# A change to a kernel

A Trainium2 kernel in raw Bass. Each change is traced through the code before it is run; then its result is given, and at the end why.

## The inputs

The reference program's inputs, by name, type and shape:

~~~text
x: float32 [4, 512, 128]
ctx_1024: float32 [4, 77, 128]
mask_Bx1xSxS2_if1: int32 [4, 1, 512, 77]
mask_1x1xSxS2_if1: int32 [1, 1, 512, 77]
g_xattn: float32 [2]
g_ffn: float32 [2]
L0_xattn_Wq: float32 [128, 128]
L0_xattn_bq: float32 [128]
L0_xattn_Wk: float32 [128, 128]
L0_xattn_bk: float32 [128]
L0_xattn_Wv: float32 [128, 128]
L0_xattn_bv: float32 [128]
L0_xattn_Wo: float32 [128, 128]
L0_xattn_bo: float32 [128]
L0_ffn_gate_w: float32 [8, 128]
L0_ffn_up_w: float32 [8, 128, 128]
L0_ffn_up_b: float32 [8, 128]
L0_ffn_down_w: float32 [8, 128, 128]
L0_ffn_down_b: float32 [8, 128]
L0_ffn_sh_up_w: float32 [128, 128]
L0_ffn_sh_up_b: float32 [128]
L0_ffn_sh_down_w: float32 [128, 128]
L0_ffn_sh_down_b: float32 [128]
L1_xattn_w_q: float32 [128, 128]
L1_xattn_w_k: float32 [128, 128]
L1_xattn_w_v: float32 [128, 128]
L1_xattn_w_o: float32 [128, 128]
L1_ffn_ln1_weight: float32 [128]
L1_ffn_ln1_bias: float32 [128]
L1_ffn_ln2_weight: float32 [128]
L1_ffn_ln2_bias: float32 [128]
L1_ffn_qkv_weight: float32 [256, 128]
L1_ffn_proj_weight: float32 [128, 128]
L1_ffn_router_weight: float32 [128, 8]
L1_ffn_moe_w1: float32 [8, 128, 512]
L1_ffn_moe_w2: float32 [8, 512, 128]
~~~

## The kernel

This version passes the check below. Parts that the changes do not touch are left out, as marked.

~~~python
import concourse.bass as bass
from concourse import mybir
from contextlib import ExitStack
B, S, D, P = 4, 512, 128, 128
TPB = S // P
NT = B * TPB
H, DK, KEYS = 16, 8, 77
HK = H * KEYS
HG = 4
NKC = 3
CR = -(-4 * KEYS // NKC)
CSTART = [0, CR, 4 * KEYS - CR]
NCH = HG * NKC
GROUPS = [(0, 6), (6, 6), (12, 4)]
NA = 2 * B
E = 8
CAP = -(-(B * S * 2 * 5) // (E * 4))
XT_TILES = CAP // P
FC = 4
KV = 8
BANK = 512
SCALE = float(DK) ** -0.5
FAR = float(4 * E * CAP)
def shape_constants():
    import numpy as np
    p = np.arange(P)
    d = np.arange(D)
    vmask = np.zeros((P, NKC, D))
    for i, c0 in enumerate(CSTART):
        new = p + c0 >= (CSTART[i - 1] + CR if i else 0)
        vmask[:, i, :] = ((p[:, None] + c0) // KEYS == d // DK % 4) & new[:, None] & (p < CR)[:, None]
    parts = {
        "ident": np.eye(P),
        "hmask": (p[:, None] // DK == np.arange(H)) * SCALE,
        "vmask": vmask.reshape(P, NKC * D),
        "dest": 2 * (P * np.arange(NT)[None, :, None] + p[:, None, None]) + np.arange(2),
        "iota": np.broadcast_to(np.arange(E), (P, E)),
        "before": p[:, None] < p,
        "ones": np.ones((P, P)),
    }
    at, start = {}, 0
    parts["dest"] = parts["dest"].reshape(P, 2 * NT)
    for k, a in parts.items():
        at[k] = (start, start + a.shape[1])
        start += a.shape[1]
    return np.ascontiguousarray(np.concatenate(list(parts.values()), 1).astype(np.float32)), at
def gated_layers_kernel(nc, x, ctx_t, mask_b, mask_1, consts, at, sq, gate, up_w, down_w, cols, rows_b,
                        down_rows, gates, qkv_t, router, moe_w1, moe_w2, out):
    f32, bf16, i32, u32 = mybir.dt.float32, mybir.dt.bfloat16, mybir.dt.int32, mybir.dt.uint32
    ALU, ACT, AX = mybir.AluOpType, mybir.ActivationFunctionType, mybir.AxisListType
    ds = bass.ds
    SLOTS = range(B + 7)
    NU = E + 1
    def chunks_of(k, p):
        tau, j = divmod(3 * TPB * k + p - 4, 3)
        if tau < 0 or tau >= TPB * NA or p in (4, 5):
            return []
        return [(tau, i) for i in ((0, 1, 2) if p == 6 else (j,))]
    U0 = 3
    def mix(k):
        return k - 2 if 0 <= k - 2 < B else None
    def inner(k):
        return k - 6 if 0 <= k - 6 < B else None
    def tail(k):
        return k - 7 if 0 <= k - 7 < B else None
    def done(k):
        return k - 1 if 1 <= k <= NA else None
    def coming(k):
        return k + 1 if k + 1 < NA else None
    TAKER = dict(flipA="A", flipM="A", proj="V", gate="V", flipQ="A", prep="V", qkva="A", qkvb="A", flipX="A",
                 flipC="A", router="V", flipP="A", rank="V", out="V", q="A")
    def places(k):
        at = dict(flipA=0, flipM=0, proj=1, gate=1, flipQ=2, prep=3, qkva=3, qkvb=4, flipX=4, flipC=5, router=5,
                  flipP=6, rank=6, out=8, q=9,
                  num=4, den=5, zstats=0, xq=1, hidden=1, xl=2, attended=6, iscores=6, iexp=7, rin=5, rout=7, resid=8,
                  ivals=9, norm=10)
        if k == NA:
            at.update(qkvb=6, flipX=7, out=7, router=8, rank=9, iscores=7, iexp=8, rin=9, rout=10, ivals=9, resid=7, norm=8)
        if k == NA + 1:
            at.update(flipX=5, router=6, rank=7, iscores=5, iexp=5, rin=6, ivals=7, rout=8)
        return at
    uses = ["prep0", "flipP0", "q0"]
    slot_of = dict.fromkeys(uses, 0)
    for k in SLOTS:
        batch = dict(flipA=tail(k), flipM=mix(k), proj=tail(k), gate=mix(k), flipQ=inner(k), prep=coming(k), qkva=inner(k),
                     qkvb=inner(k), flipX=tail(k), flipC=mix(k), router=tail(k), flipP=coming(k), out=done(k), rank=tail(k),
                     q=coming(k))
        for n in sorted((n for n in batch if batch[n] is not None), key=lambda n: places(k)[n]):
            uses.append(f"{n}{batch[n]}")
            slot_of[uses[-1]] = k
    M, BANK_OF, TAKEN, BEFORE = {}, {}, {}, {}
    taken, last = {"A": 0, "V": 0}, {}
    for i, use in enumerate(uses):
        ring = 1 if mix(slot_of[use]) is not None else 2 if slot_of[use] < 2 else 3
        bank, taker = i % ring, TAKER[use.rstrip("0123456789")]
        taken[taker] += 1
        M[use], BANK_OF[use], TAKEN[use], BEFORE[use] = i, bank, (taker, taken[taker]), last.get(bank)
        last[bank] = use
    FIRST_Y = [u for u in uses if BANK_OF[u] == 2][0]
    U_BEFORE = [u for u in uses if BANK_OF[u] == 1 and slot_of[u] < 2][-1]
    ctx = ExitStack()
    with ctx:
        def sb(name, shape, dt=f32):
            return ctx.enter_context(nc.sbuf_tensor(name, shape, dt))
        def sem(name):
            return ctx.enter_context(nc.semaphore(name))
        slot_x = nc.dram_tensor("slot_x", [E * CAP, D + 1], f32, kind="Internal").ap()
        token_y = nc.dram_tensor("token_y", [2 * NT * P, D], f32, kind="Internal").ap()
        X = sb("X", [P, NT, D])
        Z = sb("Z", [P, NT, D])
        QKV = sb("QKV", [P, B, TPB * KV, 4 * DK])
        XL = sb("XL", [P, 2, NT, D + 1])
        CST = sb("CST", [P, consts.shape[1]])
        SQ = sb("SQ", [P, 10, D])
        GATE = sb("GATE", [P, E])
        RT = sb("RT", [P, E])
        UPW = sb("UPW", [P, NU, P])
        DNW = sb("DNW", [P, E, D])
        QKVT = sb("QKVT", [P, 2 * D])
        COLS = sb("COLS", [P, cols.shape[1]])
        ROWS = sb("ROWS", [P, 2, D])
        DB = sb("DB", [E + 1, D])
        TG = sb("TG", [P, 4])
        CTX = sb("CTX", [P, B, KEYS])
        CTX4 = sb("CTX4", [P, B, 4, KEYS])
        KT = sb("KT", [P, KEYS])
        KEXP = sb("KEXP", [P, 2, HK])
        BVM = sb("BVM", [P, NKC, D])
        VX = sb("VX", [P, 3, NKC, D])
        MZB = sb("MZB", [P, NT, KEYS], i32)
        MZ1 = sb("MZ1", [P, TPB, KEYS], i32)
        ANY = sb("ANY", [P, 2])
        ANYI = sb("ANYI", [1, 2], i32)
        NEG = sb("NEG", [P, 2])
        HALF = sb("HALF", [P, TPB])
        BEFB = sb("BEFB", [P, P], bf16)
        ONEB = sb("ONEB", [P, P], bf16)
        ST = sb("ST", [P, 2, TPB, 6])
        MV = sb("MV", [P, 2, TPB, 2])
        VE = sb("VE", [P, 2, TPB])
        RS = sb("RS", [P, 2, TPB])
        XP = sb("XP", [P, TPB, D])
        XM = sb("XM", [P, TPB, D])
        XQ = sb("XQ", [P, TPB, D])
        FP = sb("FP", [P, S])
        FM = sb("FM", [P, S])
        FQ = sb("FQ", [P, S])
        FA = sb("FA", [P, S])
        FR = sb("FR", [P, S])
        OF = sb("OF", [P, S])
        QT = sb("QT", [P, 2, S])
        MX = sb("MX", [P, H])
        PR = sb("PR", [P, 3, HK])
        PT = sb("PT", [P, NCH, S])
        RD = sb("RD", [P, S])
        XR = sb("XR", [P, TPB, D])
        GBO = sb("GBO", [P, D])
        LG = sb("LG", [P, NT, E])
        M8 = sb("M8", [P, NT, E])
        I8 = sb("I8", [P, NT, E], u32)
        IF = sb("IF", [P, NT, 2])
        OH = sb("OH", [P, 2, NT, E])
        LM = sb("LM", [P, TPB, E])
        EX = sb("EX", [P, TPB, E])
        CM = sb("CM", [P, TPB, E + 1])
        CW = sb("CW", [P, TPB, E])
        DN = sb("DN", [P, TPB])
        RC = sb("RC", [P, TPB])
        CMT = sb("CMT", [E + 1, S])
        SL = sb("SL", [P, 2, S])
        YA = sb("YA", [P, TPB, D])
        AO = sb("AO", [P, TPB, D])
        PRD = sb("PRD", [P, B, S])
        XE = sb("XE", [P, 2, XT_TILES, D + 1])
        DEST = sb("DEST", [P, 2, XT_TILES], u32)
        W1 = sb("W1", [P, 2, FC * P])
        W2 = sb("W2", [P, 2, FC, D])
        SC = sb("SC", [P, B, TPB * H])
        SM = sb("SM", [P, TPB * H])
        SR = sb("SR", [P, TPB * H])
        CB = sb("CB", [P, 2 * NT, E], bf16)
        RK = sb("RK", [P, NT, E])
        TK = sb("TK", [P, 2, TPB, E])
        SLT = sb("SLT", [P, 3, 2, TPB])
        KEEP = sb("KEEP", [P, 2, NT])
        DNW1 = sb("DNW1", [P, NT])
        WT = sb("WT", [P, 2, NT])
        SCI = sb("SCI", [P, NT, 2], u32)
        SPARE = sb("SPARE", [P, 4])
        ZERO = sb("ZERO", [P, D + 1])
        pt_flat = PT[:, :, :].rearrange("p a k -> p (a k)")
        GT = [pt_flat[:, i * FC * CAP:(i + 1) * FC * CAP].rearrange("p (f n) -> p f n", f=FC) for i in range(2)]
        XT = KEXP[:, :, :].rearrange("p a k -> p (a k)")[:, 0:2 * CAP].rearrange("p (i n) -> p i n", i=2)
        YS = PRD[:, :, :].rearrange("p t k -> p (t k)")[:, 0:2 * CAP].rearrange("p (i c d) -> p i c d", i=2, d=D)
        GA = QKV[:, :, :, :].rearrange("p s n d -> p (s n d)").rearrange("p (t k d) -> p t k d", t=NT, k=2)
        def const(name, rows=P):
            return CST[0:rows, at[name][0]:at[name][1]]
        ident = const("ident")
        vmask = const("vmask").rearrange("p (i d) -> p i d", i=NKC)
        col = {n: COLS[:, i:i + 1] for i, n in enumerate(
            ["bq0", "bk0", "zero", "ln1w", "ln1b", "ln2w", "ln2b"] + [f"up{e}" for e in range(NU)])}
        S0, S1, T_, NUM, DEN, U_, Y_, M_ = [ctx.enter_context(nc.psum_tensor(n, [P, BANK], f32))
                                            for n in ("S0", "S1", "T", "NUM", "DEN", "U", "Y", "M")]
        SBK = [S0, S1]
        def sems(text):
            return [sem(n) for n in text.split()]
        small_loaded, masks_loaded, att_loaded, x_loaded, rest_loaded, ffn_loaded, w_loaded0, w_loaded1 = sems(
            "small_loaded masks_loaded att_loaded x_loaded rest_loaded ffn_loaded w_loaded0 w_loaded1")
# ... lines 209 to 212 left out
        kt_ready, kexp_ready, vx_ready, xr_ready, dve_done, var_ready, rstd_ready = sems(
            "kt_ready kexp_ready vx_ready xr_ready dve_done var_ready rstd_ready")
        xp_ready, xm_ready, xq_ready, xl_ready, xl2_ready, m_ready, act_took, dve_took = sems("xp_ready xm_ready xq_ready xl_ready xl2_ready m_ready act_took dve_took")
        scores_ready, scores_taken, probs_ready, ptrans_ready, pt_ready, pv_ready, o_ready = sems(
            "scores_ready scores_taken probs_ready ptrans_ready pt_ready pv_ready o_ready")
        x_updated, z_ready, exp_in, exp_out, comb_ready, up_ready, silu_ready, down_ready, y_taken = sems(
            "x_updated z_ready exp_in exp_out comb_ready up_ready silu_ready down_ready y_taken")
        in_scores, in_exp, ao_ready, top_in, top_exp, cb_ready, slots_ready, scattered = sems(
            "in_scores in_exp ao_ready top_in top_exp cb_ready slots_ready scattered")
        xe_loaded0, xe_loaded1, xe_flipped, xt_ready, eup_ready, gelu_ready, edown_ready, ye_ready, dests_ready = sems(
            "xe_loaded0 xe_loaded1 xe_flipped xt_ready eup_ready gelu_ready edown_ready ye_ready dests_ready")
# ... lines 224 to 227 left out
        xe_loaded, w_loaded = [xe_loaded0, xe_loaded1], [w_loaded0, w_loaded1]
        def headed(ap, n):
            return ap.rearrange("p (h k) -> p h k", h=n)
        def xs(b):
            return X[:, b * TPB:(b + 1) * TPB, :].rearrange("p t d -> p (t d)")
        def bank(use):
            return [M_, U_, Y_][BANK_OF[use]]
        def took(eng, use):
            taker, n = TAKEN[use]
            eng.wait_ge(act_took if taker == "A" else dve_took, n)
        def wait(eng, semaphore, value):
            if value > 0:
                eng.wait_ge(semaphore, value)
        block = ctx.enter_context(nc.Block())
        @block.sync
        def _(sp):
# ... lines 244 to 257 left out
            sp.dma_start(QKVT[:, :], qkv_t).then_inc(ffn_loaded, 16)
            sp.dma_start(RT[:, :], router).then_inc(ffn_loaded, 16)
            sp.wait_ge(zero_ready, 1)
            sp.dma_start(slot_x.rearrange("(p q) d -> p q d", p=P),
                         ZERO[:, :].unsqueeze(1).broadcast_to([P, E * CAP // P, D + 1])).then_inc(slots_blank, 16)
            half_y = token_y.rearrange("(i p q) d -> i p q d", i=2, p=P)
            for i in range(2):
                sp.dma_start(half_y[i], ZERO[:, 0:D].unsqueeze(1).broadcast_to([P, NT, D])).then_inc(y_blank, 16)
            for i in range(2):
                sp.dma_start(W1[:, i, :], moe_w1[:, i]).then_inc(w_loaded[i], 16)
                sp.dma_start(W2[:, i, :, :], moe_w2[:, i]).then_inc(w_loaded[i], 16)
            sp.wait_ge(scattered, 16 * 2 * NT)
            slots = slot_x.rearrange("(e c p) d -> p e c d", c=XT_TILES, p=P)
            for i in range(2):
                sp.dma_start(XE[:, i, :, :], slots[:, i]).then_inc(xe_loaded[i], 16)
            with sp.Fori(0, E // 2 - 1) as pair:
                for i in range(2):
                    nxt = ds(pair * 2 + (2 + i), 1)
                    sp.wait_ge(xe_flipped, pair * 2 + (i + 1))
                    sp.wait_ge(dests_ready, pair * 2 + (i + 1))
                    sp.dma_start(XE[:, i:i + 1, :, :], slots[:, nxt]).then_inc(xe_loaded[i], 16)
                    sp.wait_ge(edown_ready, pair * 2 + (i + 1))
                    sp.dma_start(W1[:, i:i + 1, :], moe_w1[:, nxt]).then_inc(w_loaded[i], 16)
                    sp.dma_start(W2[:, i:i + 1, :, :], moe_w2[:, nxt]).then_inc(w_loaded[i], 16)
            for i in range(2):
                sp.wait_ge(y_out[i], 16 * XT_TILES * (E // 2))
            for s in range(B):
                sp.dma_start(GA[:, s * TPB:(s + 1) * TPB, :, :],
                             token_y[2 * s * S:2 * (s + 1) * S, :].rearrange("(t p j) d -> p t j d", p=P, j=2)).then_inc(gathered[s], 16)
            for s in range(B):
                sp.wait_ge(final_ready, s + 1)
                sp.dma_start(out[s * S:(s + 1) * S, :].rearrange("(t p) d -> p t d", p=P),
                             X[:, s * TPB:(s + 1) * TPB, :]).then_inc(out_stored, 16)
            sp.wait_ge(out_stored, 16 * B)
        @block.gpsimd
        def _(pool):
            nc.gpsimd.memset(HALF[:, :], -0.5)
            nc.gpsimd.memset(NEG[:, 0:1], -60000.0)
            nc.gpsimd.memset(NEG[:, 1:2], -1e9)
            nc.gpsimd.memset(CM[:, :, E:E + 1], 1.0)
            nc.gpsimd.memset(CB[:, 0:NT, :], 0.0)
            nc.gpsimd.memset(ZERO[:, D:D + 1], FAR)
            nc.gpsimd.memset(ZERO[:, 0:D], 0.0).then_inc(zero_ready, 1)
            norms = [0]
            def rstd():
                n = norms[0]
                norms[0] += 1
                pool.wait_ge(var_ready, n + 1)
                nc.gpsimd.tensor_tensor(RS[:, n % 2, :], VE[:, n % 2, :], HALF[:, :], ALU.pow).then_inc(rstd_ready, 1)
            def keys(k):
                pool.wait_ge(kt_ready, k + 1)
                wait(pool, scores_ready, 3 * TPB * (k - 1))
                nc.gpsimd.tensor_tensor(headed(KEXP[:, k % 2, :], H), KT[:, :].unsqueeze(1).broadcast_to([P, H, KEYS]),
                                        const("hmask").unsqueeze(2).broadcast_to([P, H, KEYS]), ALU.mult).then_inc(kexp_ready, 1)
            pool.wait_ge(zero_ready, 1)
            rstd()
            pool.wait_ge(small_loaded, 16 * 5)
            nc.gpsimd.tensor_copy(CTX4[:, :, :, :], CTX[:, :, :].unsqueeze(2).broadcast_to([P, B, 4, KEYS])).then_inc(ctx4_ready, 1)
            for i in range(NKC):
                ins = nc.gpsimd.tensor_tensor(BVM[:, i, :], vmask[:, i, :], ROWS[:, 1, :], ALU.mult)
            ins.then_inc(consts_ready, 1)
            keys(0)
            pool.wait_ge(masks_loaded, 32)
            nc.gpsimd.tensor_scalar(MZB[:, :, :], MZB[:, :, :], 0.0, None, ALU.is_equal)
            nc.gpsimd.tensor_scalar(MZ1[:, :, :], MZ1[:, :, :], 0.0, None, ALU.is_equal).then_inc(maskz_ready, 1)
            pool.wait_ge(tanh_ready, 1)
            nc.gpsimd.tensor_scalar(GBO[:, :], ROWS[:, 0, :], TG[:, 0:1], None, ALU.mult).then_inc(gbo_ready, 1)
            nc.gpsimd.tensor_copy(BEFB[:, :], const("before"))
            nc.gpsimd.tensor_copy(ONEB[:, :], const("ones")).then_inc(pool_ready, 1)
            for j in range(2):
                ins = nc.gpsimd.tensor_copy(XL[:, j, :, D], const("dest").rearrange("p (t j) -> p t j", j=2)[:, :, j])
            ins.then_inc(dest_ready, 1)
            pool.wait_ge(dest_ready, 1)
            pool.wait_ge(slots_blank, 16)
            pool.wait_ge(gbo_ready, 1)
            pool.wait_ge(x_loaded, 16)
            pool.wait_ge(rest_loaded, 16)
            for k in SLOTS:
                if inner(k) is not None:
                    rstd()
                if tail(k) is not None:
                    rstd()
                if coming(k) is not None:
                    rstd()
                    keys(k + 1)
                if 1 <= k <= B:
                    b = k - 1
                    if b:
                        took(pool, f"out{b - 1}")
                    nc.gpsimd.tensor_tensor(XR[:, :, :], X[:, b * TPB:(b + 1) * TPB, :],
                                            GBO[:, :].unsqueeze(1).broadcast_to([P, TPB, D]), ALU.add).then_inc(xr_ready, 1)
                if done(k) is not None:
                    rstd()
                if tail(k) is not None:
                    T = slice(tail(k) * TPB, (tail(k) + 1) * TPB)
                    pool.wait_ge(xl_ready, tail(k) + 1)
                    nc.gpsimd.tensor_copy(XL[:, 1, T, 0:D], XL[:, 0, T, 0:D]).then_inc(xl2_ready, 1)
                    pool.wait_ge(xl2_ready, tail(k) + 1)
                    pool.wait_ge(slots_ready, tail(k) + 1)
                    for T in range(tail(k) * TPB, (tail(k) + 1) * TPB):
                        for j in range(2):
                            nc.gpsimd.indirect_dma_start(
                                out=slot_x, out_offset=bass.IndirectOffsetOnAxis(ap=SCI[:, T, j:j + 1], axis=0),
                                in_=XL[:, j, T, :], in_offset=None, bounds_check=E * CAP - 1, oob_is_err=False).then_inc(scattered, 16)
            def passed(c):
                return nc.gpsimd.tensor_tensor(SPARE[:, c:c + 1], HALF[:, 0:1], HALF[:, 0:1], ALU.mult)
            pool.wait_ge(y_blank, 32)
            nc.gpsimd.memset(SPARE[:, :], 0.0).then_inc(ys_free, 2)
            pool.wait_ge(ys_free, 2)
            with pool.Fori(0, E // 2) as pair:
                for i in range(2):
                    pool.wait_ge(xe_loaded[i], pair * 16 + 16)
                    passed(0)
                    nc.gpsimd.tensor_copy(DEST[:, i, :], XE[:, i, :, D]).then_inc(dests_ready, 1)
                    pool.wait_ge(dests_ready, pair * 2 + (i + 1))
                    passed(1)
                    pool.wait_ge(ye_ready, pair * 2 + (i + 2))
                    passed(2)
                    for c in range(XT_TILES):
                        nc.gpsimd.indirect_dma_start(
                            out=token_y, out_offset=bass.IndirectOffsetOnAxis(ap=DEST[:, i, c:c + 1], axis=0),
                            in_=YS[:, i, c, :], in_offset=None, bounds_check=2 * NT * P - 1, oob_is_err=False).then_inc(y_out[i], 16)
                    pool.wait_ge(y_out[i], pair * (16 * XT_TILES) + 16 * XT_TILES)
                    passed(3).then_inc(ys_free, 1)
        @block.scalar
        def _(act):
            act.wait_ge(small_loaded, 16 * 5)
            nc.scalar.activation(TG[:, :], TG[:, :], ACT.Tanh).then_inc(tanh_ready, 1)
            def m_out(use, dst, bias=None, scale=1.0, rows=P):
                act.wait_ge(m_ready, M[use] + 1)
                if bias is None:
                    nc.scalar.activation(dst, bank(use)[0:rows, :], ACT.Copy).then_inc(act_took, 1)
                else:
                    nc.scalar.activation(dst, bank(use)[0:rows, :], ACT.Identity, bias=bias, scale=scale).then_inc(act_took, 1)
            def queries(k):
                wait(act, scores_ready, 3 * TPB * (k - 1))
                m_out(f"q{k}", QT[:, k % 2, :], bias=col["bq0" if k < B else "zero"])
            def chunk(tau, j):
                k, t = tau // TPB, tau % TPB
                wait(act, pv_ready, k)
                act.wait_ge(ptrans_ready, 3 * tau + j + 1)
                nc.scalar.activation(PT[0:CR, 4 * j:4 * j + 4, t * P:(t + 1) * P],
                                     T_[0:CR, :].rearrange("p (c n) -> p c n", c=4), ACT.Copy).then_inc(pt_ready, 1)
            def silu(b, e):
                n = NU * b + e
                act.wait_ge(up_ready, n + 1)
                wait(act, down_ready, n - 1)
                nc.scalar.activation(SL[:, n % 2, :], U_[:, :], ACT.Silu, bias=col[f"up{e}"]).then_inc(silu_ready, 1)
            m_out("flipP0", FP[:, :])
            queries(0)
            for k in SLOTS:
                mb, ib, tb, nb = mix(k), inner(k), tail(k), coming(k)
                at = places(k)
                for p in range(3 * TPB):
                    tau = TPB * k + p // 3
                    if p == at["flipA"] and tb is not None:
                        m_out(f"flipA{tb}", FA[:, :])
# ... lines 415 to 418 left out
                    if p == at["qkva"] and ib is not None:
                        m_out(f"qkva{ib}", QKV[:, ib, 0:2 * KV, :].rearrange("p n d -> p (n d)"))
                    if p == at["qkvb"] and ib is not None:
                        m_out(f"qkvb{ib}", QKV[:, ib, 2 * KV:4 * KV, :].rearrange("p n d -> p (n d)"))
                    if p == at["flipX"] and tb is not None:
                        m_out(f"flipX{tb}", FR[:, :], bias=col["ln2b"], scale=col["ln2w"])
                    if p == at["flipC"] and mb is not None:
                        m_out(f"flipC{mb}", CMT[:, :], rows=E + 1)
# ... lines 427 to 434 left out
                    if p == at["gate"] and mb is not None:
                        act.wait_ge(exp_in, mb + 1)
                        nc.scalar.activation(EX[:, :, :], EX[:, :, :], ACT.Exp).then_inc(exp_out, 1)
                    if p == at["iexp"] and ib is not None:
                        act.wait_ge(in_scores, ib + 1)
                        nc.scalar.activation(SC[:, 0:ib + 1, :], SC[:, 0:ib + 1, :], ACT.Exp, scale=SCALE).then_inc(in_exp, 1)
                    if p % 3 == 2 and tau < TPB * NA:
                        act.wait_ge(scores_taken, 3 * (tau + 1))
                        nc.scalar.activation(PR[:, tau % 3, :], PR[:, tau % 3, :], ACT.Exp).then_inc(probs_ready, 1)
            act.wait_ge(top_in, 1)
            nc.scalar.activation(WT[:, 1, :], WT[:, 1, :], ACT.Exp).then_inc(top_exp, 1)
            half = CAP // 2
            with act.Fori(0, E // 2) as pair:
                for i in range(2):
# ... lines 449 to 453 left out
        def _(dve):
            links = [0]
            def link(ins):
                links[0] += 1
                ins.then_inc(dve_done, 1)
                dve.wait_ge(dve_done, links[0])
            norms = [0]
            def stats(src):
                n = norms[0] % 2
                for t in range(TPB):
                    ins = nc.vector.bn_stats(ST[:, n, t, :], src(t))
                link(ins)
                for t in range(TPB):
                    ins = nc.vector.bn_aggr(MV[:, n, t, :], ST[:, n, t, :])
                link(ins)
                nc.vector.tensor_scalar(VE[:, n, :], MV[:, n, :, 1], 1e-5, None, ALU.add).then_inc(var_ready, 1)
            def apply(src, dst, done):
                n = norms[0] % 2
                norms[0] += 1
                dve.wait_ge(rstd_ready, norms[0])
                for t in range(TPB):
                    ins = nc.vector.tensor_scalar(dst(t), src(t), MV[:, n, t, 0:1], RS[:, n, t:t + 1], ALU.subtract, ALU.mult)
                ins.then_inc(done, 1)
            def tile_of(buf, b):
                return lambda t: buf[:, b * TPB + t, :]
            def prep(k):
                dve.wait_ge(m_ready, M[f"prep{k}"] + 1)
                wait(dve, kexp_ready, k)
                nc.vector.tensor_scalar(KT[:, :], bank(f"prep{k}")[:, 0:KEYS], col["bk0" if k < B else "zero"], None, ALU.add).then_inc(kt_ready, 1)
                v = VX[0:CR, k % 3, :, :].rearrange("p i d -> p (i d)")
                wait(dve, pv_ready, k - 2)
                ins = nc.vector.tensor_tensor(v, bank(f"prep{k}")[0:CR, P:P + NKC * D], const("vmask", CR), ALU.mult)
                ins.then_inc(dve_took, 1)
                if k < B:
                    took(dve, f"prep{k}")
                    nc.vector.tensor_tensor(v, v, BVM[0:CR, :, :].rearrange("p i d -> p (i d)"), ALU.add).then_inc(vx_ready, 1)
            def groups(tau, g, hidden):
                l, mz = (0, MZB[:, tau, :]) if tau < NT else (1, MZ1[:, tau % TPB, :])
                h0, n = GROUPS[g]
                v = 3 * tau + g
                sc = headed(SBK[v % 2][:, 0:n * KEYS], n)
                dve.wait_ge(scores_ready, v + 1)
                with dve.If_ne(hidden, 0):
                    nc.vector.copy_predicated(sc, mz.unsqueeze(1).broadcast_to([P, n, KEYS]),
                                              NEG[:, l:l + 1].unsqueeze(2).broadcast_to([P, n, KEYS])).then_inc([hidden0, hidden1][l], 1)
                    dve.wait_ge([hidden0, hidden1][l], v % (3 * NT) + 1)
                link(nc.vector.reduce_max(MX[:, h0:h0 + n], sc, AX.X))
                if g == 0:
                    wait(dve, ptrans_ready, 3 * (tau - 2))
                nc.vector.tensor_tensor(headed(PR[:, tau % 3, h0 * KEYS:(h0 + n) * KEYS], n), sc,
                                        MX[:, h0:h0 + n].unsqueeze(2).broadcast_to([P, n, KEYS]),
                                        ALU.subtract).then_inc(scores_taken, 1)
            def attended(k):
                dve.wait_ge(pv_ready, k + 1)
                link(nc.vector.reciprocal(RD[:, :], DEN[:, :]))
                wait(dve, m_ready, M[f"out{k - 1}"] + 1 if k else 0)
                nc.vector.tensor_tensor(OF[:, :], NUM[:, :], RD[:, :], ALU.mult).then_inc(o_ready, 1)
            def residual(k):
                l, b = k // B, k % B
                dve.wait_ge(m_ready, M[f"out{k}"] + 1)
                if l == 0:
                    dve.wait_ge(xr_ready, b + 1)
                rest = XR[:, :, :].rearrange("p t d -> p (t d)") if l == 0 else xs(b)
                nc.vector.scalar_tensor_tensor(out=xs(b), in0=bank(f"out{k}")[:, :], scalar=TG[:, 2 * l:2 * l + 1], in1=rest,
                                               op0=ALU.mult, op1=ALU.add).then_inc(dve_took, 1)
                took(dve, f"out{k}")
            def top2(lg, T0, n):
                for T in range(n):
                    ins = nc.vector.max_index(I8[:, T0 + T, :], M8[:, T0 + T, :], lg[:, T, :])
                link(ins)
                link(nc.vector.tensor_copy(IF[:, T0:T0 + n, :], I8[:, T0:T0 + n, 0:2]))
                for j in range(2):
                    ins = nc.vector.tensor_tensor(OH[:, j, T0:T0 + n, :], const("iota").unsqueeze(1).broadcast_to([P, n, E]),
                                                  IF[:, T0:T0 + n, j:j + 1].broadcast_to([P, n, E]), ALU.is_equal)
                link(ins)
            def gating_in(b):
                dve.wait_ge(m_ready, M[f"gate{b}"] + 1)
                nc.vector.tensor_copy(LM[:, :, :].rearrange("p t e -> p (t e)"), bank(f"gate{b}")[:, 0:TPB * E]).then_inc(dve_took, 1)
                took(dve, f"gate{b}")
                for t in range(TPB):
                    ins = nc.vector.max(M8[:, t, :], LM[:, t, :])
                link(ins)
                nc.vector.tensor_tensor(EX[:, :, :], LM[:, :, :], M8[:, 0:TPB, 0:1].broadcast_to([P, TPB, E]),
                                        ALU.subtract).then_inc(exp_in, 1)
            def gating_out(b):
                dve.wait_ge(exp_out, b + 1)
                link(nc.vector.tensor_tensor(CW[:, :, :], EX[:, :, :], OH[:, 0, 0:TPB, :], ALU.mult))
                link(nc.vector.reduce_sum(DN[:, :], CW[:, :, :], AX.X))
                link(nc.vector.tensor_scalar(DN[:, :], DN[:, :], 1e-20, None, ALU.add))
                link(nc.vector.reciprocal(RC[:, :], DN[:, :]))
                nc.vector.tensor_tensor(CM[:, :, 0:E], CW[:, :, :], RC[:, :].unsqueeze(2).broadcast_to([P, TPB, E]), ALU.mult).then_inc(comb_ready, 1)
                dve.wait_ge(comb_ready, b + 1)
            def unit(b, e):
# ... lines 547 to 550 left out
                if e == E:
                    ins = nc.vector.tensor_tensor(ya, Y_[:, :], ya, ALU.add)
                for t in range(TPB if e < E else 0):
                    y, w = Y_[:, t * P:(t + 1) * P], CM[:, t, e:e + 1]
                    if e == 0:
                        ins = nc.vector.tensor_scalar(YA[:, t, :], y, w, None, ALU.mult)
                    else:
                        ins = nc.vector.scalar_tensor_tensor(out=YA[:, t, :], in0=y, scalar=w, in1=YA[:, t, :], op0=ALU.mult, op1=ALU.add)
                ins.then_inc(y_taken, 1)
            def mixed(b):
                dve.wait_ge(y_taken, NU * (b + 1))
                nc.vector.scalar_tensor_tensor(out=xs(b), in0=YA[:, :, :].rearrange("p t d -> p (t d)"), scalar=TG[:, 1:2],
                                               in1=xs(b), op0=ALU.mult, op1=ALU.add).then_inc(x_updated, 1)
                dve.wait_ge(x_updated, b + 1)
            def by_head(ap):
                return ap.rearrange("p (n j d) -> p n j d", j=2, d=DK)
            def kv_of(t, which):
                return QKV[:, t, :, (2 + which) * DK:(3 + which) * DK].unsqueeze(2).broadcast_to([P, TPB * KV, 2, DK])
            def inner_scores(s):
                took(dve, f"qkvb{s}")
                q = QKV[:, s, :, 0:2 * DK].rearrange("p n (j d) -> p n j d", j=2)
                for t in range(s + 1):
                    ins = nc.vector.tensor_tensor(by_head(PRD[:, t, :]), q, kv_of(t, 0), ALU.mult)
                link(ins)
                link(nc.vector.reduce_sum(SC[:, 0:s + 1, :], PRD[:, 0:s + 1, :].rearrange("p t (n d) -> p t n d", d=DK), AX.X))
                link(nc.vector.reduce_max(SM[:, :], SC[:, 0:s + 1, :].rearrange("p t n -> p n t"), AX.X))
                nc.vector.tensor_tensor(SC[:, 0:s + 1, :], SC[:, 0:s + 1, :], SM[:, :].unsqueeze(1).broadcast_to([P, s + 1, TPB * H]),
                                        ALU.subtract).then_inc(in_scores, 1)
            def inner_values(s):
# ... lines 580 to 586 left out
                for t in range(s + 1):
                    dst = ao if t == 0 else PRD[:, t, :]
                    w = SC[:, t, :].rearrange("p (n j) -> p n j", j=2).unsqueeze(3).broadcast_to([P, TPB * KV, 2, DK])
                    ins = nc.vector.tensor_tensor(by_head(dst), w, kv_of(t, 1), ALU.mult)
# ... lines 591 to 595 left out
            def routing_in(b):
                T0 = b * TPB
                dve.wait_ge(m_ready, M[f"router{b}"] + 1)
                nc.vector.tensor_copy(LG[:, T0:T0 + TPB, :].rearrange("p t e -> p (t e)"), bank(f"router{b}")[:, 0:TPB * E]).then_inc(dve_took, 1)
                took(dve, f"router{b}")
                for T in range(T0, T0 + TPB):
                    ins = nc.vector.max(M8[:, T, :], LG[:, T, :])
                link(ins)
                top2(LG[:, T0:T0 + TPB, :], T0, TPB)
                nc.vector.tensor_tensor(CB[:, NT + T0:NT + T0 + TPB, :], OH[:, 0, T0:T0 + TPB, :], OH[:, 1, T0:T0 + TPB, :],
                                        ALU.add).then_inc(cb_ready, 1)
            def routing_out(b):
                T = slice(b * TPB, (b + 1) * TPB)
                rank, slot, far = (SLT[:, i, :, :] for i in range(3))
                dve.wait_ge(m_ready, M[f"rank{b}"] + 1)
                nc.vector.tensor_copy(RK[:, T, :].rearrange("p t e -> p (t e)"), bank(f"rank{b}")[:, 0:TPB * E]).then_inc(dve_took, 1)
                took(dve, f"rank{b}")
                link(nc.vector.tensor_tensor(TK[:, :, :, :], RK[:, T, :].unsqueeze(1).broadcast_to([P, 2, TPB, E]), OH[:, :, T, :], ALU.mult))
                link(nc.vector.reduce_sum(rank, TK[:, :, :, :], AX.X))
                link(nc.vector.tensor_scalar(KEEP[:, :, T], rank, float(CAP), None, ALU.is_lt))
                nc.vector.scalar_tensor_tensor(out=slot, in0=IF[:, T, :].rearrange("p t j -> p j t"), scalar=float(CAP), in1=rank,
                                               op0=ALU.mult, op1=ALU.add)
                link(nc.vector.tensor_scalar(far, KEEP[:, :, T], -FAR, FAR, ALU.mult, ALU.add))
                nc.vector.tensor_tensor(SCI[:, T, :].rearrange("p t j -> p j t"), far, slot, ALU.add).then_inc(slots_ready, 1)
            def flipped(use):
                if use in M:
                    dve.wait_ge(m_ready, M[use] + 1)
# ... lines 623 to 633 left out
            dve.wait_ge(anyint_ready, 1)
            hidden = [dve.alloc_register(f"hidden{l}") for l in range(2)]
            for l in range(2):
                dve.reg_load(hidden[l], ANYI[0:1, l:l + 1])
            dve.wait_ge(rest_loaded, 16)
            for k in SLOTS:
                mb, ib, tb, ab, nb = mix(k), inner(k), tail(k), done(k), coming(k)
                at = places(k)
                for p in range(3 * TPB):
                    if mb is not None and p > U0:
                        unit(mb, p - 1 - U0)
                    if k < NA:
                        groups(TPB * k + p // 3, p % 3, hidden[k // B])
                    if p == at["zstats"] and ib is not None:
                        stats(tile_of(Z, ib))
                    if p == at["xq"] and ib is not None:
                        flipped(f"flipQ{ib - 1}")
                        apply(tile_of(Z, ib), lambda t: XQ[:, t, :], xq_ready)
                    if p == at["hidden"] and tb is not None:
                        zs = Z[:, tb * TPB:(tb + 1) * TPB, :].rearrange("p t d -> p (t d)")
                        dve.wait_ge(m_ready, M[f"proj{tb}"] + 1)
                        nc.vector.tensor_tensor(zs, bank(f"proj{tb}")[:, :], zs, ALU.add).then_inc(dve_took, 1)
                        took(dve, f"proj{tb}")
                        stats(tile_of(Z, tb))
                    if p == at["gate"] and mb is not None:
                        gating_in(mb)
                    if p == at["gate"] + 1 and mb is not None:
                        top2(LM, 0, TPB)
                        link(nc.vector.tensor_tensor(OH[:, 0, 0:TPB, :], OH[:, 0, 0:TPB, :], OH[:, 1, 0:TPB, :], ALU.add))
                    if p == at["xl"] and tb is not None:
                        if tb == 0:
                            dve.wait_ge(dest_ready, 1)
                        apply(tile_of(Z, tb), lambda t: XL[:, 0, tb * TPB + t, 0:D], xl_ready)
                    if p == at["prep"] - 1 and nb is not None:
                        stats(tile_of(X, nb % B))
                    if p == at["gate"] + 2 and mb is not None:
                        gating_out(mb)
                    if p == at["prep"] and nb is not None:
                        prep(nb)
                        flipped(f"flipP{k}")
                        apply(tile_of(X, nb % B), lambda t: XP[:, t, :], xp_ready)
                    if p == at["rin"] and tb is not None:
                        routing_in(tb)
                    if p == at["attended"] and ab is not None:
                        attended(ab)
                    if p == at["iscores"] and ib is not None:
                        inner_scores(ib)
                    if p == at["rout"] and tb is not None:
                        routing_out(tb)
                    if p == at["resid"] and ab is not None:
                        residual(ab)
                        stats(tile_of(X, ab % B))
                    if p == at["ivals"] and ib is not None:
                        inner_values(ib)
                    if p == at["norm"] and ab is not None:
                        b = ab % B
                        if ab < B:
                            flipped(f"flipM{b - 1}")
                            apply(tile_of(X, b), lambda t: XM[:, t, :], xm_ready)
                        else:
                            apply(tile_of(X, b), tile_of(Z, b), z_ready)
                            dve.wait_ge(z_ready, b + 1)
# ... lines 696 to 710 left out
            def inputs(i, flips):
                dve.wait_ge(xe_flipped, flips)
                nc.vector.tensor_scalar(XT[:, i, 0:BANK], S0[:, :], col["ln2w"], col["ln2b"], ALU.mult, ALU.add)
                nc.vector.tensor_scalar(XT[:, i, BANK:CAP], S1[:, 0:CAP - BANK], col["ln2w"], col["ln2b"],
                                        ALU.mult, ALU.add).then_inc(xt_ready, 1)
            def outputs(i, downs):
                dve.wait_ge(edown_ready, downs)
                dve.wait_ge(ys_free, downs)
                ys = YS[:, i, :, :].rearrange("p c d -> p (c d)")
                nc.vector.tensor_copy(ys[:, 0:BANK], Y_[:, :])
                nc.vector.tensor_copy(ys[:, BANK:CAP], NUM[:, 0:CAP - BANK]).then_inc(ye_ready, 1)
            inputs(0, 1)
            with dve.Fori(0, E // 2 - 1) as pair:
# ... lines 724 to 739 left out
        def _(pe):
            mm = nc.tensor.matmul
            def free(use):
                if BEFORE[use] is not None:
                    took(pe, BEFORE[use])
                if use == FIRST_Y:
                    pe.wait_ge(y_taken, NU * B)
                if BEFORE[use] == U_BEFORE:
                    pe.wait_ge(silu_ready, NU * B)
            def flip(use, src, src_ready, value):
                pe.wait_ge(src_ready, value)
                free(use)
                for t in range(TPB):
                    tile = src(t)
                    ins = nc.tensor.transpose(bank(use)[0:tile.shape[1], t * P:(t + 1) * P], tile, ident)
                ins.then_inc(m_ready, 1)
            def project(use, src, w, width=D, tiles=range(TPB)):
                free(use)
                for i, t in enumerate(tiles):
                    ins = mm(bank(use)[:, i * width:(i + 1) * width], src[:, t * P:(t + 1) * P], w, start=True, stop=True)
                ins.then_inc(m_ready, 1)
            def prep(k):
                l, b = k // B, k % B
                free(f"prep{k}")
                mm(bank(f"prep{k}")[:, 0:KEYS], SQ[:, 4 * l + 1, :], CTX[:, b, :], start=True, stop=True)
                if k == 0:
                    pe.wait_ge(ctx4_ready, 1)
                ctx4 = CTX4[:, b, :, :].rearrange("p h k -> p (h k)")
                for i, c0 in enumerate(CSTART):
                    ins = mm(bank(f"prep{k}")[0:CR, P + i * D:P + (i + 1) * D], ctx4[:, c0:c0 + CR],
                             SQ[:, 4 * l + 2, :], start=True, stop=True)
                ins.then_inc(m_ready, 1)
            def queries(k):
                took(pe, f"flipP{k}")
                free(f"q{k}")
                mm(bank(f"q{k}")[:, :], SQ[:, 4 * (k // B), :], FP[:, :], start=True, stop=True).then_inc(m_ready, 1)
            def scores(tau, g):
                k, t = tau // TPB, tau % TPB
                h0, n = GROUPS[g]
                v = 3 * tau + g
                if t == 0 and g == 0:
                    pe.wait_ge(kexp_ready, k + 1)
                    took(pe, f"q{k}")
                wait(pe, scores_taken, v - 1)
                mm(SBK[v % 2][:, 0:n * KEYS], QT[:, k % 2, t * P:(t + 1) * P], KEXP[:, k % 2, h0 * KEYS:(h0 + n) * KEYS],
                   start=True, stop=True).then_inc(scores_ready, 1)
            def chunks(tau, j):
                w = 3 * tau + j
                if j == 0:
                    pe.wait_ge(probs_ready, tau + 1)
                wait(pe, pt_ready, w)
                for c in range(4 * j, 4 * j + 4):
                    c0 = c // NKC * 4 * KEYS + CSTART[c % NKC]
                    ins = nc.tensor.transpose(T_[0:CR, (c % 4) * P:(c % 4 + 1) * P],
                                              PR[:, tau % 3, c0:c0 + CR], ident)
                ins.then_inc(ptrans_ready, 1)
            def values(k, bank):
                if bank is NUM:
                    pe.wait_ge(pt_ready, 3 * TPB * (k + 1))
                    if k < B:
                        pe.wait_ge(vx_ready, k + 1)
                    else:
                        took(pe, f"prep{k}")
                    wait(pe, o_ready, k)
                for i in range(NKC):
                    for hg in range(HG):
                        w = VX[0:CR, k % 3, i, 32 * hg:32 * hg + 32] if bank is NUM else vmask[0:CR, i, 0:32]
                        ins = mm(bank[32 * hg:32 * hg + 32, :], w, PT[0:CR, hg * NKC + i, :],
                                 start=(i == 0), stop=(i == NKC - 1), tile_position=(0, 32 * hg))
                if bank is DEN:
                    ins.then_inc(pv_ready, 1)
            def ranks(b):
                pe.wait_ge(cb_ready, b + 1)
                if b == 0:
                    pe.wait_ge(pool_ready, 1)
                free(f"rank{b}")
                cb = CB[:, :, :].rearrange("p t e -> p (t e)")
                c0, n = (NT + b * TPB) * E, TPB * E
                mm(bank(f"rank{b}")[:, 0:n], BEFB[:, :], cb[:, c0:c0 + n], start=True, stop=False)
                last = (b + 1) * TPB - 1
                for j in range(1, last + 1):
                    ins = mm(bank(f"rank{b}")[:, 0:n], ONEB[:, :], cb[:, c0 - j * E:c0 - j * E + n], start=False, stop=(j == last))
                ins.then_inc(m_ready, 1)
            def up(b, e):
                n = NU * b + e
                wait(pe, silu_ready, n)
                if n == 0:
                    took(pe, U_BEFORE)
                mm(U_[:, :], UPW[:, e, :], FM[:, :], start=True, stop=True).then_inc(up_ready, 1)
            def down(b, e):
                n = NU * b + e
                pe.wait_ge(silu_ready, n + 1)
                wait(pe, y_taken, n)
                h, w = SL[:, n % 2, :], (SQ[:, 9, :] if e == E else DNW[:, e, :])
                for t in range(TPB):
                    ins = mm(Y_[:, t * P:(t + 1) * P], h[:, t * P:(t + 1) * P], w, start=True, stop=(e < E))
                    if e == E:
                        ins = mm(Y_[:, t * P:(t + 1) * P], CMT[:, t * P:(t + 1) * P], DB[:, :], start=False, stop=True)
                ins.then_inc(down_ready, 1)
            pe.wait_ge(small_loaded, 16 * 5)
# ... lines 840 to 847 left out
            for k in SLOTS:
                mb, ib, tb, ab, nb = mix(k), inner(k), tail(k), done(k), coming(k)
                at = places(k)
                for p in range(3 * TPB):
# ... lines 852 to 854 left out
                    if p == at["flipM"] and mb is not None:
                        flip(f"flipM{mb}", lambda t: XM[:, t, :], xm_ready, mb + 1)
                    if p == at["proj"] and tb is not None:
                        took(pe, f"flipA{tb}")
                        project(f"proj{tb}", FA, SQ[:, 8, :])
                    if p == at["gate"] and mb is not None:
                        took(pe, f"flipM{mb}")
# ... lines 862 to 866 left out
                    if p == at["qkva"] and ib is not None:
                        took(pe, f"flipQ{ib}")
                        project(f"qkva{ib}", FQ, QKVT[:, :], width=2 * D, tiles=(0, 1))
                    if p == at["qkvb"] and ib is not None:
                        project(f"qkvb{ib}", FQ, QKVT[:, :], width=2 * D, tiles=(2, 3))
                    if p == at["flipX"] and tb is not None:
# ... lines 873 to 901 left out
            def flips(i, loads, e):
                pe.wait_ge(xe_loaded[i], loads * 16)
                pe.wait_ge(xt_ready, e)
                for c in range(XT_TILES):
                    ins = nc.tensor.transpose(SBK[c // 4][:, (c % 4) * P:(c % 4 + 1) * P], XE[:, i, c, 0:D], ident)
                ins.then_inc(xe_flipped, 1)
            def hidden(i, loads, e, gelus):
                pe.wait_ge(w_loaded[i], loads * 32)
                pe.wait_ge(xt_ready, e + 1)
                for q in range(2 * FC):
                    if gelus is not None or q > 3:
                        pe.wait_ge(gelu_ready, (gelus if gelus is not None else 0) + (q - 3))
                    mm([T_, DEN, U_, M_][q % 4][:, 0:half], W1[:, i, (q // 2) * P:(q // 2 + 1) * P],
                       XT[:, i, (q % 2) * half:(q % 2 + 1) * half], start=True, stop=True).then_inc(eup_ready, 1)
            def output(i, e, gelus):
                pe.wait_ge(gelu_ready, gelus)
                pe.wait_ge(ye_ready, e + 1)
                for c in range(XT_TILES):
                    dst = Y_[:, c * P:(c + 1) * P] if c < 4 else NUM[:, 0:P]
                    for f in range(FC):
                        ins = mm(dst, GT[i][:, f, c * P:(c + 1) * P], W2[:, i, f, :], start=(f == 0), stop=(f == FC - 1))
                ins.then_inc(edown_ready, 1)
# ... lines 924 to 938 left out
def kernel(**inputs):
# ... lines 940 to 945 left out
    consts, at = shape_constants()
# ... lines 947 to 973 left out
    args = {n: nc.dram_tensor(n, v.shape, mybir.dt.from_np(v.dtype), kind="ExternalInput").ap() for n, v in arrays.items()}
    out = nc.dram_tensor("out", (B * S, D), mybir.dt.float32, kind="ExternalOutput").ap()
    gated_layers_kernel(nc, at=at, out=out, **args)
# ... lines 977 to 979 left out
~~~

## The check

Each version is built for the chip and then run in the instruction-level simulator with its race detector on. The run must end, and the outputs must be finite and agree with the reference within bounds. A version can fail by a data race, a semaphore race, a deadlock, NaN or inf, wrong values, a read of memory that it has not written, or a refusal by the build. The simulator fills memory that was never written with NaN and refuses most reads of bytes that still belong to an earlier tile.

## Change 1, to the kernel above

~~~diff
--- before.py
+++ after.py
@@ -52,10 +52,12 @@
     SLOTS = range(B + 7)
     NU = E + 1
     def chunks_of(k, p):
+        if k == NA:
+            return [(TPB * NA - 1, j) for j in range(3)] if p == 0 else []
         tau, j = divmod(3 * TPB * k + p - 4, 3)
-        if tau < 0 or tau >= TPB * NA or p in (4, 5):
+        if tau < 0 or tau >= TPB * NA or p == 4:
             return []
-        return [(tau, i) for i in ((0, 1, 2) if p == 6 else (j,))]
+        return [(tau, i) for i in {5: (0,), 6: (1, 2)}.get(p, (j,))]
     U0 = 3
     def mix(k):
         return k - 2 if 0 <= k - 2 < B else None
@@ -75,7 +77,8 @@
                   num=4, den=5, zstats=0, xq=1, hidden=1, xl=2, attended=6, iscores=6, iexp=7, rin=5, rout=7, resid=8,
                   ivals=9, norm=10)
         if k == NA:
-            at.update(qkvb=6, flipX=7, out=7, router=8, rank=9, iscores=7, iexp=8, rin=9, rout=10, ivals=9, resid=7, norm=8)
+            at.update(num=1, den=2, proj=2, hidden=3, attended=4, qkvb=3, out=5, xl=5, iscores=5, resid=6, iexp=6, flipX=6,
+                      norm=7, router=7, rank=8, rin=8, ivals=9, rout=9)
         if k == NA + 1:
             at.update(flipX=5, router=6, rank=7, iscores=5, iexp=5, rin=6, ivals=7, rout=8)
         return at
@@ -309,6 +312,17 @@
                 wait(pool, scores_ready, 3 * TPB * (k - 1))
                 nc.gpsimd.tensor_tensor(headed(KEXP[:, k % 2, :], H), KT[:, :].unsqueeze(1).broadcast_to([P, H, KEYS]),
                                         const("hmask").unsqueeze(2).broadcast_to([P, H, KEYS]), ALU.mult).then_inc(kexp_ready, 1)
+            def scatter(b):
+                T = slice(b * TPB, (b + 1) * TPB)
+                pool.wait_ge(xl_ready, b + 1)
+                nc.gpsimd.tensor_copy(XL[:, 1, T, 0:D], XL[:, 0, T, 0:D]).then_inc(xl2_ready, 1)
+                pool.wait_ge(xl2_ready, b + 1)
+                pool.wait_ge(slots_ready, b + 1)
+                for T in range(b * TPB, (b + 1) * TPB):
+                    for j in range(2):
+                        nc.gpsimd.indirect_dma_start(
+                            out=slot_x, out_offset=bass.IndirectOffsetOnAxis(ap=SCI[:, T, j:j + 1], axis=0),
+                            in_=XL[:, j, T, :], in_offset=None, bounds_check=E * CAP - 1, oob_is_err=False).then_inc(scattered, 16)
             pool.wait_ge(zero_ready, 1)
             rstd()
             pool.wait_ge(small_loaded, 16 * 5)
@@ -337,6 +351,8 @@
                     rstd()
                 if tail(k) is not None:
                     rstd()
+                if tail(k - 1) is not None:
+                    scatter(tail(k - 1))
                 if coming(k) is not None:
                     rstd()
                     keys(k + 1)
@@ -348,17 +364,7 @@
                                             GBO[:, :].unsqueeze(1).broadcast_to([P, TPB, D]), ALU.add).then_inc(xr_ready, 1)
                 if done(k) is not None:
                     rstd()
-                if tail(k) is not None:
-                    T = slice(tail(k) * TPB, (tail(k) + 1) * TPB)
-                    pool.wait_ge(xl_ready, tail(k) + 1)
-                    nc.gpsimd.tensor_copy(XL[:, 1, T, 0:D], XL[:, 0, T, 0:D]).then_inc(xl2_ready, 1)
-                    pool.wait_ge(xl2_ready, tail(k) + 1)
-                    pool.wait_ge(slots_ready, tail(k) + 1)
-                    for T in range(tail(k) * TPB, (tail(k) + 1) * TPB):
-                        for j in range(2):
-                            nc.gpsimd.indirect_dma_start(
-                                out=slot_x, out_offset=bass.IndirectOffsetOnAxis(ap=SCI[:, T, j:j + 1], axis=0),
-                                in_=XL[:, j, T, :], in_offset=None, bounds_check=E * CAP - 1, oob_is_err=False).then_inc(scattered, 16)
+            scatter(B - 1)
             def passed(c):
                 return nc.gpsimd.tensor_tensor(SPARE[:, c:c + 1], HALF[:, 0:1], HALF[:, 0:1], ALU.mult)
             pool.wait_ge(y_blank, 32)
~~~

### Trace

1. The hunks in order.
 - `chunks_of`: a new early return for `k == NA`; for other k the skip shrinks from p in (4, 5) to p == 4, and p=5 gives chunk 0, p=6 chunks 1 and 2. It steers PE transposes into `T_`, ACT copies into `PT`, and `ptrans_ready`/`pt_ready`.
 - `places(NA)`: new positions for num, den, proj, hidden, attended, qkvb, out, xl, iscores, resid, iexp, flipX, norm, router, rank, rin, ivals and rout. Through `uses` this alters `M`, `BANK_OF`, `TAKEN` and `BEFORE` for slot 8.
 - Pool: a new `scatter(b)` with the old scatter body (`XL`, `SCI`, `xl_ready`, `xl2_ready`, `slots_ready`, `scattered`).
 - Pool: `scatter(tail(k - 1))` called after the tail `rstd()`.
 - Pool: the inline block removed from the slot's end, and `scatter(B - 1)` added after the loop.

2. Constants: TPB = 4, NA = 8, B = 4, so taus run 0 to 31, each with three chunks, 96 in all. SLOTS is 0 to 10, p is 0 to 11. `tau, j = divmod(12k + p - 4, 3)`.

3. Which chunks does a first slot give under the new code? k=0: p=0..3 gives tau < 0, so nothing; p=4 is skipped; p=5 is divmod(1, 3) = tau 0, list (0,); p=6 is divmod(2, 3) = tau 0, list (1, 2); p=7, 8, 9 give (1,0), (1,1), (1,2); p=10, 11 give (2,0), (2,1). Then k=1: p=0 is divmod(8, 3) = (2,2), and p=1..3 give (3,0), (3,1), (3,2). So a slot's last two taus spill into the next slot: one chunk of tau 4k+2 and all three of 4k+3. The p=5 and p=6 split loses nothing and keeps ascending order.

4. Is the earlier p=5 chunk safe on `PT`? ACT `chunk` does `wait(act, pv_ready, k)` before it overwrites PT, and `values(k-1, DEN)` at den=5 increments `pv_ready` after its last matmul. The PE side writes only `T_` and waits `pt_ready` for w = 12k, the count of all earlier chunks. PE does not need the new PT copy in order to reach DEN unless it runs chunk 1 first, which sits at p=6. The exact order of calls inside p=5 is left out, but `chunks(4k, 0)` waits only on `probs_ready` 4k+1 and `pt_ready` 12k, both independent of `pv_ready` k. No cycle arises from this split.

5. What does the last stretch give? k=7: p=7..9 is divmod(87..89, 3) = (29,0), (29,1), (29,2). p=10 is divmod(90, 3) = (30,0). p=11 is divmod(91, 3) = (30,1). The slot ends there, with (30,2) outstanding.

6. Who issues (30,2)? Formerly k=8, p=0: divmod(92, 3) = (30,2), and p=1..3 gave (31,0..2). Now k=8 is NA, and `return [(TPB * NA - 1, j) for j in range(3)] if p == 0 else []` gives (31,0), (31,1), (31,2) at p=0 and nothing else. For k=9, p=0, the general branch has tau = 104 // 3 = 34, which is at least 32, so it is empty. Chunk (30,2) appears in no list. The new code emits 95 chunks, not 96.

7. Does anything depend on that chunk? In PE `chunks(31, 0)`, w = 3·31 + 0 = 93 and `wait(pe, pt_ready, w)` needs 93. `pt_ready` is incremented only by ACT `chunk`, once per call. The calls before tau 31 are 3·30 = 90 for taus 0 to 29, plus (30,0) and (30,1), making 92. PE thus waits for 93 with 92 available.

8. Could ACT supply the 93rd increment? Its next call is `chunk(31, 0)`, with `act.wait_ge(ptrans_ready, 3 * tau + j + 1)` = 94. `ptrans_ready` stands at 92, since PE has issued 92 `chunks` calls, and PE is stopped before the 93rd. ACT waits on PE and PE waits on ACT. The callers of `chunks_of` are among the left-out lines, unchanged by the diff. With 92 as the total before (31,0), no placement inside p=0 helps, because both engines take the same list. Were the `chunks` wait somehow passed, `values(7, NUM)` needs `pt_ready` at 3·4·8 = 96 and could see at most 95.

9. Is there an earlier fault, from the moved Pool work? For k = 8, 9, 10, `scatter(tail(k-1))` takes b = 0, 1, 2 and `scatter(B - 1)` takes 3, so each batch is scattered once and in order; `scattered` still totals 32 DMAs × 16 = 16·2·NT. The first call is in slot 8, on `XL` rows written in slot 7; the copy waits `xl_ready` b+1, the DMA waits `xl2_ready` and `slots_ready`. DVE writes later batches into other rows of `XL` and `SCI`. This is closed by those waits. The Pool `rstd` order in slot 8 (inner, tail, done) matches the DVE stats at p=0, 3 and 6. Before slot 8 no moved work runs except the absence of slot 7's late scatter, and nothing in slot 7 waits on `scattered`.

10. Do the new slot-8 positions add anything? The applies fall at p=1, 5 and 7, each before the next stats, so `norms` parity holds: stats 0, apply 1, stats 3, apply 5, stats 6, apply 7. out at 5 follows attended at 4, resid at 6 follows out, flipX at 6 follows xl at 5, rin at 8 follows router at 7, rout at 9 follows rank at 8. These orders agree with the sorted `uses`. The inner_values body is partly left out, and nothing here rests on it. In any case PE stops at p=0 of slot 8 or at its first use of the missing chunk.

11. Would the stall be observed as a stop rather than bad data? DVE in slot 8 reaches `attended(7)`, which waits `pv_ready` 8; that needs values(7), behind the stuck PE. Pool then waits for `var_ready` of the done stats, and SP waits for all of `scattered`. The Trainium skill names unsatisfiable semaphore waits as a usual cause of a kernel-level hang. No output is ever stored.

12. Forecast: the dropped chunk (30,2) is certain on every schedule, since the count is fixed in Python. PE waits for `pt_ready` 93 with 92 given, ACT waits for `ptrans_ready` 94 with 92 given, and the rest queue behind them. The moved scatter and the reordered places show no fault that would be met earlier. The version should deadlock at the start of slot 8.

Verdict before the run: it deadlocks (chance of passing: 3 in 100).

### Result

The version deadlocked.

~~~text
DeadlockException: Deadlock detected!
simulate(): machine quiescent with 43 timeline(s) still parked — deadlock:
  core 0 I-234: parked on SemWait { wait: SyncWait { sync_type: semaphore, id: 127, ant_name: Some("var_ready"), wait_mode: sem_ge_imm, wait_value: Some(20), wait_reg: None }, receive_overhead_ns: 35 }
  core 0 I-2905: parked on SemWait { wait: SyncWait { sync_type: semaphore, id: 134, ant_name: Some("m_ready"), wait_mode: sem_ge_imm, wait_value: Some(56), wait_reg: None }, receive_overhead_ns: 7 }
[cut]
~~~

## Trying a fix

Steps 6 to 8 found it. In the cut message, DVE's `m_ready` 56 is `M["proj1"]` + 1, behind stuck PE; Pool's `var_ready` 20 is slot 8's tail `rstd()`, fed by `stats` after `proj1`. The repair must list (30, 2) before tau 31, in `chunks_of`, shared by both engines.

~~~diff
--- before.py
+++ after.py
@@ -54,5 +54,5 @@
     def chunks_of(k, p):
         if k == NA:
-            return [(TPB * NA - 1, j) for j in range(3)] if p == 0 else []
+            return [(TPB * NA - 2, 2)] + [(TPB * NA - 1, j) for j in range(3)] if p == 0 else []
         tau, j = divmod(3 * TPB * k + p - 4, 3)
         if tau < 0 or tau >= TPB * NA or p == 4:
~~~

The list now holds 96 chunks in ascending order, so `pt_ready` can reach 93 before (31, 0) and 96 before `values(7, NUM)` at p=1. The risk is four chunks at one p: if the left-out PE and ACT lines placed them on opposite sides of `flipA1`, both engines would block. The printed slot-8 positions agree with `uses`, and the `norms` order holds, so a second hidden fault seems unlikely. Chance of passing: 88 in 100.

The patched version passed the check.

The run confirms the forecast of a pass; the patched version was not run on a chip. The patch cures the fault, adds no wait beyond those of the restored chunk's own calls and gives up no part of the change. "if the left-out PE and ACT lines placed them on opposite sides of `flipA1`, both engines would block" is true one way only: PE's chunks first, ACT's `flipA1` copy first. That sentence rests on left-out lines, as it says. No hunk was tested alone.

## Why change 1 failed

Both engines take their work from `chunks_of`, and their cumulative counts fit only if it lists every chunk once, in ascending order. That rule comes from the code's counts. Before the change the general branch protected these lines: its `divmod` ran on across the slot boundary, so the remainder of slot 7 came out at the start of slot 8. On a chip (not run) this would hang too, since the hang page of the Trainium skill names unsatisfiable semaphore waits as a usual cause.

The trace in hindsight. The forecast before the first run was right. Steps 5 and 6 decided it, by running `chunks_of` at k = 7 and k = 8 and finding that (30, 2) "appears in no list"; the counts of steps 7 and 8 hold.

Step 11 is false in the secondary queue. "DVE in slot 8 reaches `attended(7)`": `hidden` at p=3 comes before attended at p=4, and waits for a `proj1` that PE never issues. "Pool then waits for `var_ready` of the done stats": that would be 21, and the message prints 20. Step 1 also slips twice, without effect on the verdict. `ivals` is 9 for `NA` before and after the change. `TAKEN` does not change either, since in `uses` only `out7` and `flipX1` swap places and they have different takers.

Step 8 noted that the callers of `chunks_of` are left out. The patched version, which differs from the failing one only in this list, passed with the scatter move and the reordered places in it, so these brought no fault that the check finds.

To carry over. When a change special-cases the last slot of a software pipeline, list the work items of the slot before it and of the special case, and check that every index appears once, because one missing item leaves the cumulative semaphore counts of both engines short.
